# A change to a kernel

A Trainium2 kernel in raw Bass for eight cores. Each change is traced through the code before it is run; then its result is given, and at the end why.

## The inputs

From the reference program:

~~~python
kernel_name = 'mk_hybrid_d1_jaxref_r4_1b2991'
~~~

The reference program's inputs, by name, type and shape, before any split over the cores:

~~~text
L0_attn_a_x: float32 [2, 1024, 1024]
L0_attn_a_w_attn: float32 [3072, 1024]
L0_attn_a_w_proj: float32 [1024, 1024]
L0_attn_a_adapter_wte: float32 [10, 1024]
L0_attn_a_gating: float32 [1]
L0_attn_b_Wqk_w: float32 [256, 1024]
L0_attn_b_Wqk_b: float32 [256]
L0_attn_b_Wv_w: float32 [128, 1024]
L0_attn_b_Wv_b: float32 [128]
L0_attn_b_Wo_w: float32 [1024, 128]
L0_attn_b_Wo_b: float32 [1024]
L0_ffn_W_base: float32 [1024, 1024]
L0_ffn_b_base: float32 [1024]
L0_ffn_W_router: float32 [8, 1024]
L0_ffn_b_router: float32 [8]
L0_ffn_lora_A: float32 [8, 1024, 16]
L0_ffn_lora_B: float32 [8, 16, 1024]
~~~

## The kernel

This version passes the check below. Parts that the changes do not touch are left out, as marked.

~~~python
from contextlib import ExitStack
import concourse.bass as bass
from concourse import mybir
F32 = mybir.dt.float32
I32 = mybir.dt.int32
F32R = mybir.dt.float32r
BF16 = mybir.dt.bfloat16
ALU = mybir.AluOpType
ACT = mybir.ActivationFunctionType
AX = mybir.AxisListType
P = 128
NCORES = 8
BATCHES = 2
SHARE = NCORES // BATCHES
T = 1024
C = 1024
TT = T // P
CC = C // P
HALF = 512
OWN = T // SHARE
OT = OWN // P
NH, HD = 32, 32
G = NH * HD // P
# ... lines 24 to 29 left out
MASKED = -1e30
# ... lines 31 to 38 left out
JOBS = 11
Q0, Q1, K0, K1, KEYS_VALUES, V0, V1, SCORES0, SCORES1, TURN0, TURN1 = range(JOBS)
class Heads:
    def __init__(self):
        order = ((0, 1), (7, 1), (1, 1), (6, 1), (2, 1), (5, 1), (3, 1), (4, 1), (0, 0), (3, 0), (1, 0), (2, 0))
        self.main = [(t, max(t * P, h * HALF), (h + 1) * HALF) for t, h in order]
        order = ((2, 0), (4, 1), (5, 1), (6, 0), (7, 0), (7, 1), (6, 1), (3, 0), (1, 0), (4, 0), (0, 0), (5, 0))
        self.max = [(t, h * HALF, min((h + 1) * HALF, (t + 1) * P), t if h == 0 else 4 + t) for t, h in order]
        self.n = len(self.main)
        self.items = self.n + 1
        self.slots = 4 * self.n
# ... lines 50 to 56 stand in the diff
def build_program(nc, x_in, w_qkv, w_proj, adapter, gating, rope_cos, rope_sin, w_base, b_base, w_lora_in,
                  b_router, w_lora_out, wb_qkv, bb_qkv, wb_out, bb_out, own_share, own_rows, out):
    with ExitStack() as ctx:
        top = nc.sbuf_usable_end
        class Region:
            def __init__(self, start):
                self.at = start
            def __call__(self, name, shape, dtype):
# ... lines 65 to 67 left out
                t = nc.alloc_sbuf_tensor_at(name, shape, dtype, offset=self.at)
                self.at += (n + 31) // 32 * 32
                assert self.at <= top, (name, self.at, top)
                return t
            def split(self, name, shape):
                return [self(f"{name}_{s}", shape, F32R) for s in ("hi", "lo")]
        def sem(name):
            return ctx.enter_context(nc.semaphore(name))
        def scratch(name, shape):
            return nc.dram_tensor(name, shape, F32, kind="Internal").ap()
        def raw(ap):
            return ap.bitcast(F32)
# ... lines 80 to 86 stand in the diff
        gate = keep("gate", [P, 1], F32)
        b_rout = keep("b_rout", [P, NE], F32)
        b_qkv = keep("b_qkv", [P, 3], F32)
        share = keep("share", [P, SHARE], F32)
        rows = keep("rows", [P, OT], I32)
        xt = keep.split("xt", [P, CC, T])
        dense = Region(keep.at)
        X = dense("X", [P, TT, C], F32)
        over_w = dense.at
# ... lines 96 to 99 left out
        over_sp = Region(dense.at)
# ... lines 101 to 103 left out
        at_lb_raw = dense.at
        over_raw = Region(dense.at)
# ... lines 106 to 127 left out
        phl = att.split("prob", [P, HA.ring, HALF])
# ... lines 129 to 131 left out
        rot = att("rot", [P, T], F32)
        over_tables = att.at
        assert over_tables == over_w
        cos = att("cos", [P, T], F32)
        sin = att("sin", [P, T], F32)
        wq = [att.split(f"wq{p}", [P, CC, P]) for p in range(3)]
        wq_raw = att("wq_raw", [P, CC, P], F32)
        assert att.at == over_w + (2 * T + 7 * CC * P) * 4
        qst = att("qst", [98, 4, T], F32R)
        kst = att("kst", [98, 4, T], F32R)
# ... lines 142 to 150 left out
        src = [att.split(f"src{p}", [P, T]) for p in "qk"]
        turn = att("turn", [P, T], F32)
# ... lines 153 to 201 left out
        def aux(g, job):
# ... lines 203 to 209 left out
        c_set = sem("c_set")
        c_in, at_in, at_hi, at_lo = sem("c_in"), sem("at_in"), sem("at_hi"), sem("at_lo")
        akv_mm, akv_out, akv_tr = sem("akv_mm"), sem("akv_out"), sem("akv_tr")
# ... lines 213 to 220 left out
        class AttentionSems:
            def __init__(self, n):
                self.max_ready, self.max_used = sem(f"{n}max_ready"), sem(f"{n}max_used")
                self.m_ready, self.mh_done = sem(f"{n}m_ready"), sem(f"{n}mh_done")
                self.st_ready, self.exp_done = sem(f"{n}st_ready"), sem(f"{n}exp_done")
# ... lines 226 to 232 stand in the diff
                self.v_hi, self.v_lo, self.fill = sem(f"{n}v_hi"), sem(f"{n}v_lo"), sem(f"{n}fill")
                self.aug_in = [sem(f"{n}aug_in{i}") for i in range(2)]
                self.stk_in = [sem(f"{n}stk_in{i}") for i in range(4)]
        a_vt_in, y_added = sem("a_vt_in"), sem("y_added")
        SA = AttentionSems("a_")
# ... lines 238 to 250 left out
        turned, sin_done, cos_done, rope_done = sem("turned"), sem("sin_done"), sem("cos_done"), sem("rope_done")
# ... lines 252 to 260 left out
        class DenseSems:
            def __init__(self, n, parts):
                self.w_in = [sem(f"{n}w_in{i}") for i in range(parts)]
                self.w_hi, self.w_lo = sem(f"{n}w_hi"), sem(f"{n}w_lo")
# ... lines 265 to 277 left out
        def dve_norm_statistics(dve, i, t):
# ... lines 279 to 285 left out
            dve.tensor_scalar(rs[:, 0, t:t + 1], mv[:, t, 1:2], EPS, None, ALU.add).then_inc(ln_stat, 1)
        def dve_norm_scale(dve, i, t):
# ... lines 288 to 292 left out
            dve.scalar_tensor_tensor(out=tmp, in0=inv, scalar=inv, in1=var, op0=ALU.mult,
                                     op1=ALU.mult).then_inc(ln_scale, 1)
            dve.wait_ge(ln_scale, n + 2)
            dve.tensor_scalar(tmp, tmp, -0.5, 1.5, ALU.mult, ALU.add).then_inc(ln_scale, 1)
            dve.wait_ge(ln_scale, n + 3)
            dve.tensor_tensor(inv, inv, tmp, ALU.mult).then_inc(ln_scale, 1)
            dve.wait_ge(ln_scale, n + 4)
            if i == 0:
                dve.scalar_tensor_tensor(out=tmp, in0=mv[:, t, 0:1], scalar=-1.0, in1=inv, op0=ALU.mult,
                                         op1=ALU.mult).then_inc(ln_shift, 1)
# ... lines 303 to 305 left out
            dve.tensor_scalar(xn[:, t % 2, :], norm_from(i, t), mv[:, t, 0:1], inv,
                              ALU.subtract, ALU.mult).then_inc(ln_xn, 1)
        def dve_norm_lo(dve, i, t, alone):
            dve.wait_ge(ln_hi, TT * i + t + 1)
            dve.tensor_tensor(norm_to(i, 1, t), norm_bank(t, alone), raw(norm_to(i, 0, t)), ALU.subtract).then_inc(ln_lo, 1)
# ... lines 311 to 346 left out
        def sp_load_x(sp, source, parts=range(4)):
# ... lines 348 to 351 left out
        def sp_start(sp):
# ... lines 353 to 355 left out
            sp.dma_start(cos[:], rope_cos).then_inc(tab_in, 16)
# ... lines 357 to 360 left out
            sp.dma_start(share[:], own_share.broadcast_to([P, SHARE])).then_inc(c_in, 16)
            sp.dma_start(rows[:], own_rows).then_inc(c_in, 16)
            sp_a_weights(sp, 0, 1)
            sp_a_weights(sp, 0, 2)
# ... lines 365 to 382 stand in the diff
            for part in range(3):
                pool_a_weights_lo(pool, 0, part)
        def act_start(act):
            for t in range(TT + 2):
                act_norm_step(act, 0, t, alone=True)
                if t in FIRST_WEIGHTS_AT:
                    act_a_weights_hi(act, 0, FIRST_WEIGHTS_AT[t])
# ... lines 390 to 396 stand in the diff
                    dve.wait_ge(x_ld[t // 2], 16)
                dve_norm_step(dve, 0, t, alone=True)
# ... lines 399 to 405 stand in the diff
                pe_norm_step(pe, 0, t, alone=True)
                if t in EARLY_AT:
                    n = EARLY_AT.index(t)
                    if n == 0:
                        pe.wait_ge(ln_lo, TT // 2)
                    for o, a, x, start, stop in early_products[n * per_step:(n + 1) * per_step]:
                        if (n * per_step) % (3 * CC) == 0 and start:
                            pe.wait_ge(SA.w_lo, n * per_step // (3 * CC) + 1)
# ... lines 414 to 427 left out
        def pe_max(pe, g, v, first=False, last=False):
# ... lines 429 to 444 left out
            diag = k1 == (qt + 1) * P
            bank = max_bank(n)
            mm = pe.matmul(bank[:, 0:k1 - k0], qst[0:96, j % 4, qt * P:(qt + 1) * P], kst[0:96, j % 4, k0:k1],
                           start=True, stop=True)
            if diag:
                mm = pe.matmul(bank[:, k1 - k0 - P:k1 - k0], ident16[:], mask_max[:], start=False, stop=True,
                               skip_group_check=True)
            mm.then_inc(SA.max_ready, 1)
        def dve_max(dve, g, v, first=False, last=False):
# ... lines 454 to 457 left out
            if i == 1 and not (first and v == 1):
# ... lines 459 to 462 left out
                bank = max_bank(n)[0:TT, 0:P]
                dve.tensor_scalar(m_row[0][:, h % 2, :], bank, -1.0, None, ALU.mult).then_inc(SA.mh_done, 1)
                dve.wait_ge(SA.mh_done, hb + h + 1)
                dve.scalar_tensor_tensor(out=m_row[1][:, h % 2, :], in0=bank, scalar=-1.0,
                                         in1=raw(m_row[0][:, h % 2, :]), op0=ALU.mult,
                                         op1=ALU.subtract).then_inc(SA.max_used, 1)
# ... lines 469 to 475 left out
            if i == HA.n - 1:
                lo, n2 = 4, 4
                dve.wait_ge(SA.max_used, HA.items * hb + n + 1)
                dve.tensor_tensor(m_part[:, j % 2, lo:lo + n2], m_part[:, j % 2, lo:lo + n2],
                                  m_part[:, j % 2, 8:8 + n2], ALU.max).then_inc(SA.m_ready, 1)
        def sp_max_rows(sp, g, h, last=False):
            sp.wait_ge(SA.max_used, HA.items * (4 * g) + turn_index(h + 1, last) + 1)
            for s in range(2):
                sp.dma_start(raw(qst[96 + s:97 + s, h % 4, :]), raw(m_row[s][:, h % 2, :])).then_inc(SA.aug_in[h % 2], 16)
        def sp_stack(sp, g, h, first=False, parts=(0, 1)):
            rows = slice(h * HD, (h + 1) * HD)
            sp.wait_ge(SA.src_lo, rope_count(g, 2 * parts[-1] + 1))
            if not first:
                sp.wait_ge(SA.pv_done, HA.slots * (g - 1) + HA.n * (h + 1))
            for part in parts:
                stack, order = ((qst, (0, 1, 0)), (kst, (0, 0, 1)))[part]
                for i, s in enumerate(order):
                    sp.dma_start(raw(stack[32 * i:32 * i + HD, h, :]),
                                 raw(src[part][s][rows, :])).then_inc(SA.stk_in[h], 16)
        def pe_scores(pe, g, k, first=False):
            j, c = divmod(k, HA.n)
            u = HA.slots * (g) + k
            if c == 0:
                pe.wait_ge(SA.aug_in[j % 2], 32 * (2 * g + j // 2 + 1))
# ... lines 500 to 512 stand in the diff
            scores = main_bank(u)[:, 0:q1 - q0]
            act.wait_ge(SA.st_ready, u + 1)
            act.activation(scores, scores, ACT.Exp, scale=SCALE_A).then_inc(SA.exp_done, 1)
        def act_hi(act, g, k):
            kt, q0, q1 = HA.main[k % HA.n]
            u = HA.slots * g + k
            act.wait_ge(SA.exp_done, u + 1)
            if u >= HA.ring:
                act.wait_ge(SA.pv_done, u - HA.ring + 1)
            act.copy(phl[0][:, u % HA.ring, 0:q1 - q0], main_bank(u)[:, 0:q1 - q0]).then_inc(SA.hi_done, 1)
        def dve_lo(dve, g, k):
            kt, q0, q1 = HA.main[k % HA.n]
            u = HA.slots * g + k
# ... lines 526 to 531 stand in the diff
            if k < 0:
                g, k = g - 1, k + HA.slots
            j, c = divmod(k, HA.n)
# ... lines 535 to 541 stand in the diff
                pe.wait_ge(SA.y_in, y_index(g, j, half))
            for s in range(2):
                mm = pe.matmul(y_bank_a[:, q0 - half * HALF:q1 - half * HALF], vst[:, kt, value_slot(g, j), :],
                               phl[s][:, u % HA.ring, 0:q1 - q0], start=(kt == 0 and s == 0),
                               stop=True, skip_group_check=True)
# ... lines 547 to 549 left out
        def act_y(act, g, j, half):
            n = y_index(g, j, half)
            act.wait_ge(SA.pv_done, HA.slots * g + HA.n * j + HA.last[half] + 1)
# ... lines 553 to 555 left out
        def sp_y(sp, g, j, half):
            n = y_index(g, j, half)
            sp.wait_ge(SA.y_in, n + 1)
            if g and j == 0 and half == 1:
                sp.wait_ge(y_mul, g)
            heads, cols, at = slice(32 * j, 32 * j + 32), slice(half * HALF, (half + 1) * HALF), 32 * j + 16 * half
            sp.dma_start(y[heads, cols], y_out[0:32, n % 2, :]).then_inc(SA.y_rows[n % 2], 16)
            sp.dma_start(y_low[heads, cols], y_out[32:64, n % 2, :]).then_inc(SA.y_rows[n % 2], 16)
            sp.dma_start(d_col[at:at + 16, :], y_out[64:65, n % 2, :]).then_inc(SA.y_rows[n % 2], 16)
        def result_at(g, k):
            if k >= 0 and k in HA.result:
                return g, *HA.result[k]
            if g and k + HA.slots in HA.result:
                return g - 1, *HA.result[k + HA.slots]
# ... lines 570 to 578 left out
        PROJECT_AT = {Q0: range(41, 48), Q1: range(0, 7), K0: range(7, 14), K1: range(14, 21), V0: range(25, 30), V1: range(30, 35)}
        KEYS_VALUES_AT, TURN_KEYS_AT = range(21, 25), 26
        SCORES_AT, TURN_V_AT = (36, 37), (38, 39)
        COPY_OUT_AT = {0: Q0, 7: Q1, 14: K0, 21: K1, 30: V0, 35: V1}
        ADAPTER_EVICT, ADAPTER_OUT_AT = 25, (37, 38)
# ... lines 584 to 591 stand in the diff
        def proj_count(g, job):
            part = (Q0, Q1, K0, K1, V0, V1).index(job)
            return (part + 2) // 2 if g == 0 else 6 * g - 3 + part + 1
        def job_bank(g, job):
            return banks[:, 7, :] if (g, job) == (1, Q0) else aux(g, job)
        def pe_job(pe, g, job):
            part, half = {Q0: (0, 0), Q1: (0, 1), K0: (1, 0), K1: (1, 1), V0: (2, 0), V1: (2, 1)}[job]
            pe.wait_ge(SA.w_lo, 3 * g + part + 1)
            if (g, job) == (1, Q0):
                pe.wait_ge(a_vt_in, 2)
            elif part == 0:
                pe.wait_ge(SA.v_lo, 2 * (g - 1) + half + 1)
            elif part == 1:
                pe.wait_ge(SA.raw_in, rope_count(g, half))
            elif half == 0:
# ... lines 607 to 610 left out
            for c in range(CC):
                for a, x in PRODUCTS:
                    yield (job_bank(g, job), wq[part][a][:, c, :], xt[x][:, c, half * HALF:(half + 1) * HALF],
                           c == 0 and (a, x) == (0, 0), c == CC - 1 and (a, x) == PRODUCTS[-1])
        def pe_job_step(pe, products, slots, k):
            at, n = slots.index(k), len(slots)
            for _ in range(PROJECTION * at // n, PROJECTION * (at + 1) // n):
                o, a, x, start, stop = next(products)
                mm = pe.matmul(o, a, x, start=start, stop=stop)
                if stop:
                    mm.then_inc(SA.proj_done, 1)
        def pe_a_adapter(pe, g, half):
            pe.wait_ge(ak_in, g + 1)
            pe.wait_ge(SA.src_lo, rope_count(g, half) if g else 1)
# ... lines 625 to 629 left out
        def pe_a_adapter_keys_values(pe, g, step, steps):
# ... lines 631 to 637 left out
            for part, c in [divmod(i, CC) for i in range(step * n, (step + 1) * n)]:
# ... lines 639 to 641 left out
                if c == CC - 1:
                    mm.then_inc(akv_mm, 1)
        def act_a_adapter_keys_values(act, g):
            out = aux(g, KEYS_VALUES)
            act.wait_ge(akv_mm, 2 * g + 2)
# ... lines 647 to 656 left out
        def dve_a_adapter_keys_values(dve, g):
            dve.wait_ge(akv_tr, g + 1)
            dve.tensor_tensor(v_cur[:, 1, :], aux(g, KEYS_VALUES)[0:AK, P:2 * P], raw(v_cur[:, 0, :]),
                              ALU.subtract).then_inc(av_lo, 1)
# ... lines 661 to 671 left out
        def sp_a_adapter_values(sp, g):
            sp.wait_ge(av_lo, g + 1)
            sp.dma_start(av_dram[:, :, g * P:(g + 1) * P].rearrange("s k c -> k s c"), raw(v_cur[:])).then_inc(av_out, 16)
        def pe_a_values(pe, g, half):
            pe.wait_ge(a_vt_in, 2 * g + half + 1)
            pe.wait_ge(asc_in, 2 * g + half + 1)
            for t in range(TT // 2):
                cols = slice(half * HALF + t * P, half * HALF + (t + 1) * P)
                mm = pe.transpose(aux(g, TURN0 + half)[:, t * P:(t + 1) * P], vt[:, cols], ident[:])
            mm.then_inc(SA.aux, 1)
        def value_runs(g, half):
            first = value_slot(g, 0)
            n = min(4, VSLOTS - first)
            turned = aux(g, TURN0 + half).rearrange("p (t j d) -> p t j d", t=TT // 2, d=HD)
# ... lines 686 to 690 left out
        def act_a_values(act, g, half):
            act.wait_ge(SA.aux, 2 * g + half + 1)
            if g:
                act.wait_ge(SA.pv_done, HA.slots * (g - 1) + 3 * HA.n)
# ... lines 695 to 702 left out
        def act_a_copy_out(act, g, job):
            act.wait_ge(SA.proj_done, proj_count(g, job))
# ... lines 705 to 712 left out
            act.wait_ge(SA.src_lo, rope_count(g, job) - 2)
            half = job % 2
            act.copy(turn[:, half * HALF:(half + 1) * HALF], job_bank(g, job)).then_inc(SA.raw_in, 1)
        def act_a_adapter_out(act, g, half):
            act.wait_ge(asc_ready, 2 * g + half + 1)
            act.wait_ge(SA.src_lo, rope_count(g, 3))
            cols = slice(half * HALF, (half + 1) * HALF)
            act.copy(turn[0:4 * AK, cols], aux(g, SCORES0 + half)[0:4 * AK]).then_inc(asc_in, 1)
        def act_a_rope_hi(act, g, i):
            p, cols = i // 2, slice(i % 2 * HALF, (i % 2 + 1) * HALF)
            act.wait_ge(rope_done, rope_count(g, i))
            act.wait_ge(SA.stk_in[3], 96 * g)
            act.copy(src[p][0][:, cols], turn[:, cols]).then_inc(SA.src_hi, 1)
        def dve_a_rope(dve, g, i):
            n, cols = rope_count(g, i), slice(i % 2 * HALF, (i % 2 + 1) * HALF)
            dve.wait_ge(SA.raw_in, n)
            dve.wait_ge(rope_done, n - 2)
            dve.stream_shuffle(rot[:, cols], turn[:, cols], [(i + HD // 2) % HD for i in range(HD)]).then_inc(turned, 1)
            dve.wait_ge(turned, n)
            dve.tensor_tensor(rot[:, cols], rot[:, cols], sin[:, cols], ALU.mult).then_inc(sin_done, 1)
        def first_room(p):
            return slice(p * HALF, (p + 1) * HALF)
        def act_first_copy(act, p, half):
            if half:
                act.wait_ge(SA.proj_done, p + 1)
# ... lines 738 to 742 left out
        def act_first_hi(act, p, half):
            if half:
                act.wait_ge(rope_done, p + 1)
            else:
                act.wait_ge(early_dve, 4 * p + 4)
            act.copy(src[p][0][:, half * HALF:(half + 1) * HALF],
                     turn[:, first_room(p)]).then_inc(SA.src_hi if half else early_act, 1)
        def dve_first_rope(dve, p, half):
            copied = (SA.raw_in if half else early_act, p + 1)
            steps = [(early_dve, 4 * p + i) for i in range(1, 5)]
            if half:
                steps = [(later, p + 1) for later in (turned, cos_done, sin_done, rope_done)]
            x, x_turned, cols = turn[:, first_room(p)], rot[:, first_room(p)], slice(half * HALF, (half + 1) * HALF)
            dve.wait_ge(*copied)
            dve.stream_shuffle(x_turned, x, [(i + HD // 2) % HD for i in range(HD)]).then_inc(steps[0][0], 1)
            dve.wait_ge(*steps[0])
            dve.tensor_tensor(x, x, cos[:, cols], ALU.mult).then_inc(steps[1][0], 1)
            dve.tensor_tensor(x_turned, x_turned, sin[:, cols], ALU.mult).then_inc(steps[2][0], 1)
            dve.wait_ge(*steps[1])
            dve.wait_ge(*steps[2])
            dve.tensor_tensor(x, x, x_turned, ALU.add).then_inc(steps[3][0], 1)
        def dve_first_lo(dve, p, half):
            cols = slice(half * HALF, (half + 1) * HALF)
# ... lines 766 to 780 stand in the diff
                sp.wait_ge(SA.w_lo, n)
            sp.dma_start(wq_raw[:], w_qkv[g, p]).then_inc(SA.w_in, 16)
        def act_a_weights_hi(act, g, p):
            act.wait_ge(SA.w_in, 16 * (3 * g + p) + 16)
            act.copy(wq[p][0][:], wq_raw[:]).then_inc(SA.w_hi, 1)
# ... lines 786 to 801 stand in the diff
            sp.dma_start(rd_dram[g], r_col[:]).then_inc(rd_out, 16)
            sp.wait_ge(rd_out, 16 * n + 16)
            if last:
                sp.wait_ge(yt_out, 16 * n)
# ... lines 806 to 814 left out
        def a_result_add(eng, g):
            wait_y_rows(eng, g)
            eng.tensor_tensor(y[:], y[:], y_low[:], ALU.add).then_inc(y_added, 1)
        def a_result(eng, g):
            eng.wait_ge(rden_in, 64 * g + 64)
            eng.wait_ge(y_added, g + 1)
            eng.tensor_tensor(rden[:], y[:], rden[:], ALU.mult).then_inc(y_mul, 1)
# ... lines 822 to 825 left out
        def sp_a_adapter_store(sp, g):
            sp.wait_ge(asc_in, 2 * g + 2)
            sp.dma_start(asc_dram[4 * AK * g:4 * AK * (g + 1), :], turn[0:4 * AK, :]).then_inc(asc_out, 16)
# ... lines 829 to 856 left out
        def act_a_group(act, g, first, more):
            for k in range(HA.slots):
# ... lines 859 to 864 left out
                if more:
# ... lines 866 to 871 left out
                    if k in ADAPTER_OUT_AT:
                        act_a_adapter_out(act, g + 1, ADAPTER_OUT_AT.index(k))
                    if k in VALUES_AT:
                        act_a_values(act, g + 1, VALUES_AT.index(k))
                else:
                    act_adapter(act, k)
        def dve_a_group(dve, g, first, more):
            for k in range(HA.slots):
                dve_max(dve, g, k + HA.lead, first, last=not more)
# ... lines 881 to 883 left out
                if more:
                    if k in ROPE_DVE_AT:
                        dve_a_rope(dve, g + 1, ROPE_DVE_AT.index(k))
                    if k == ADAPTER_KEYS_DVE:
                        dve_a_adapter_keys_values(dve, g + 1)
                    if k in VALUES_AT:
                        dve_a_values(dve, g + 1, VALUES_AT.index(k))
                else:
# ... lines 892 to 914 stand in the diff
                    sp_adapter(sp, k)
                if k in WEIGHTS and more >= 2:
                    sp_a_weights(sp, g + 2, WEIGHTS.index(k))
                if k == STACKS[3]:
                    sp_stack(sp, g, 3, first)
                result = result_at(g, k - 1)
                if result:
                    sp_y(sp, *result)
                if k == DENOMINATORS and not first:
                    sp_a_result_denominators(sp, g - 1)
                if k == STORE and not first:
                    sp_a_result_store(sp, g - 1)
                if k in STACKS[:3] and more:
                    sp_stack(sp, g + 1, STACKS.index(k))
                if (k + 5) % HA.n == 0 and ((k + 5) // HA.n < 4 or more):
                    sp_max_rows(sp, g, (k + 5) // HA.n, last=not more)
                if k == ADAPTER_STORE and more:
# ... lines 932 to 955 left out
        def pe_a(pe):
            pe.wait_ge(ln_lo, TT * (1))
            for p in range(3):
                if p == 2:
                    pe.wait_ge(SA.w_lo, p + 1)
                for o, a, x, start, stop in pe_project(wq[p], halves=(1,) if p < 2 else (0, 1), out=FIRST_BANKS[p]):
                    mm = pe.matmul(o, a, x, start=start, stop=stop)
                mm.then_inc(SA.proj_done, 1)
            pe.wait_ge(at_lo, 1)
            pe.wait_ge(SA.fill, 2)
# ... lines 966 to 981 left out
        def act_a(act):
# ... lines 983 to 990 left out
            act.wait_ge(SA.proj_done, 3)
            for half in range(2):
                cols = slice(half * HALF, (half + 1) * HALF)
                act.copy(vt[:, cols], FIRST_BANKS[2][:, cols]).then_inc(a_vt_in, 1)
# ... lines 995 to 1001 left out
            act.wait_ge(SA.st_ready, HA.slots * G)
# ... lines 1003 to 1006 left out
        def dve_a(dve):
# ... lines 1008 to 1030 left out
            dve.tensor_tensor(xt[1][:, G - 1, :], y_sum[:, G - 1, :], raw(xt[0][:, G - 1, :]),
                              ALU.subtract).then_inc(ad_lo_last, 1)
# ... lines 1033 to 1045 left out
        def sp_adapter(sp, k):
            if k == 0:
                sp.wait_ge(SA.proj_done, proj_count(G - 1, V1))
# ... lines 1049 to 1052 left out
            if k in (9, 13, 16):
# ... lines 1054 to 1056 left out
                g3 = (9, 13, 16).index(k)
                for j in range(4):
                    r0 = (4 * g3 + j) * AK
                    for s in range(2):
                        sp.dma_start(raw(av[r0:r0 + AK, s, g3::3, HD * j:HD * j + HD]),
                                     v[:, s, g3::3, j, :]).then_inc(av_in, 16)
            if k == 20:
                sp.wait_ge(yt_out, 16 * (G - 1))
                for g in range(G - 1):
                    sp.dma_start(y_sum[:, g, :], yt_dram[g]).then_inc(ad_yin, 16)
            if k == 32:
# ... lines 1068 to 1074 stand in the diff
            sp.wait_ge(y_mul, G)
            sp_load_x(sp, x_in.rearrange("(t p) c -> p t c", p=P), (2, 3))
        def pe_adapter(pe, k):
            t = ad_tile(k)
# ... lines 1079 to 1113 left out
        def dve_adapter(dve, k):
            t = ad_tile(k, AD_MAX)
            if t is not None:
# ... lines 1117 to 1123 left out
                dve.tensor_tensor(e, scores, peak.unsqueeze(2).broadcast_to([P, NH, AK]), ALU.subtract).then_inc(ad_sub, 1)
            t = ad_tile(k, AD_SUM)
            if t is not None:
                e, total, inv = a_e[:, t % 2, :, :], *(a_s[:, t % 2, i, :] for i in (1, 2))
                dve.wait_ge(ad_exp, t + 1)
                dve.tensor_reduce(total, e, AX.X, ALU.add).then_inc(ad_sum, 1)
# ... lines 1130 to 1132 left out
                dve.scalar_tensor_tensor(out=e, in0=e, scalar=gate[:, 0:1], in1=inv.unsqueeze(2).broadcast_to([P, NH, AK]),
                                         op0=ALU.mult, op1=ALU.mult).then_inc(ad_p, 1)
# ... lines 1135 to 1145 left out
        def dve_adapter_y(dve, g, attended):
            dve.wait_ge(ad_mm, g + 1)
            dve.tensor_tensor(y_sum[:, g, :], av_banks(g), attended, ALU.add).then_inc(ad_y, 1)
# ... lines 1149 to 1175 left out
        def pool_adapter_zero(pool):
            for j in range(4):
                pool.wait_ge(SA.stk_in[j], 96 * G)
            pool.wait_ge(asc_out, 16 * G)
            pool.memset(raw(av[:]), 0.0).then_inc(av_zero, 1)
        def pool_adapter(pool, k):
            g = av_group(k, 3)
            if g is not None and g < G - 1:
                pool.wait_ge(ad_hi, g + 1)
                pool.tensor_tensor(xt[1][:, g, :], y_sum[:, g, :], raw(xt[0][:, g, :]), ALU.subtract).then_inc(ad_lo, 1)
        class Dense:
# ... lines 1187 to 1194 left out
            def bank(self, i):
# ... lines 1196 to 1207 left out
        def sp_dense_weights(sp, d, o, first=False):
            for q in range(d.parts):
                if not first:
                    sp.wait_ge(SD.w_lo, d.parts * (d.load_index(o) - 1) + q + 1)
                sp.dma_start(d.chunks(q), d.dram[o, :, 2 * q:2 * q + 2, :]).then_inc(SD.w_in[q], 16)
        def act_dense_weights(act, d, o, parts=range(4)):
            for q in parts:
                at_load = d.load_index(o)
                act.wait_ge(SD.w_in[q], 16 * at_load + 16)
# ... lines 1217 to 1221 left out
                act.copy(d.chunks(q, 0), d.chunks(q)).then_inc(SD.w_hi, 1)
        def dense_weights_lo(eng, d, o, parts=range(4)):
            for q in parts:
                eng.wait_ge(SD.w_hi, d.parts * d.load_index(o) + q + 1)
                eng.tensor_tensor(d.chunks(q, 1), d.chunks(q), raw(d.chunks(q, 0)), ALU.subtract).then_inc(SD.w_lo, 1)
# ... lines 1227 to 1233 left out
        def sp_ffn(sp):
            sp_dense_weights(sp, FFN, 0)
            sp_dense_weights(sp, FFN, 1)
            sp.wait_ge(SD.w_lo, 4 * (FFN.load_index(1) + 1))
# ... lines 1238 to 1243 left out
        def pool_ffn(pool):
            pool.wait_ge(f_in[2], 16)
            for t in range(TT):
                pool.wait_ge(ln_xn, TT + t + 1)
                pool.tensor_tensor(X[:, t, :], X[:, t, :], bias_row[:], ALU.add).then_inc(f_bias, 1)
# ... lines 1249 to 1254 left out
        def lora_lo(eng, i):
            (hi, lo), source = lora_weights[i]
            eng.wait_ge(f_hi, i + 1)
            eng.tensor_tensor(lo, source, raw(hi), ALU.subtract).then_inc(f_lo, 1)
# ... lines 1259 to 1289 left out
        def dve_routing(dve, f, tiles, z_bank):
            step = [0]
            def done(ins):
                step[0] += 1
                ins.then_inc(f_dve, 1)
                dve.wait_ge(f_dve, F_DVE * f + step[0])
# ... lines 1296 to 1333 left out
        def dve_weighted(dve, f, n, weights_bank):
            dve.wait_ge(f_wt, f + 1)
            dve.wait_ge(f_hsb, f + 1)
            dve.tensor_tensor(h_sb[:, 0:n], weights_bank, h_sb[:, 0:n], ALU.mult).then_inc(f_hw, 1)
            dve.wait_ge(f_hwhi, f + 1)
            dve.tensor_tensor(hw[1][:, 0:n], h_sb[:, 0:n], raw(hw[0][:, 0:n]), ALU.subtract).then_inc(f_hwlo, 1)
        def dve_dense(dve, d):
            n = 2 * TT
            for i in range(n):
# ... lines 1343 to 1347 left out
                for m in d.finished(i):
# ... lines 1349 to 1356 left out
                    dve.tensor_tensor(x, d.bank(m), x, ALU.add).then_inc(SD.added, 1)
# ... lines 1358 to 1366 left out
        def pe_lora_in(pe, f, x_t, n, first_bank):
            for bank, cols in lora_banks(first_bank, n, "logits"):
                pe.wait_ge(ln_lo, TT * (2 * f + 1) + cols.stop // P)
                for c in range(CC):
                    pe.matmul(bank[0:2 * NE], lg[:, c, :], x_t[0][:, c, cols], start=c == 0, stop=False, skip_group_check=True)
                    mm = pe.matmul(bank[0:NE], lg[:, c, 0:NE], x_t[1][:, c, cols], start=False, stop=c == CC - 1,
                                   skip_group_check=True)
# ... lines 1374 to 1399 left out
        def pe_dense(pe, d):
            n = 2 * TT
            for i in range(n):
# ... lines 1403 to 1409 left out
                if not d.ffn and i == 0:
                    pe.wait_ge(SA.lo_done, HA.slots * G)
                    for early in range(RING):
                        if early == 3:
                            pe.wait_ge(SA.y_in, 8 * G)
                        for c in range(CC - 1):
                            if early == 0 and c % 2 == 0:
                                pe.wait_ge(SD.w_lo, c // 2 + 1)
# ... lines 1418 to 1421 left out
                for q in range(d.parts):
                    if t == 0:
                        pe.wait_ge(SD.w_lo, d.parts * d.load_index(o) + q + 1)
# ... lines 1425 to 1472 left out
        def sp_b(sp):
            def stacks(pr):
                for head in (2 * pr, 2 * pr + 1):
                    rows_h = slice(head * HDB, (head + 1) * HDB)
                    for stack, source, order in ((k_stk, k_src, (0, 0, 1)), (q_stk, q_src, (0, 1, 0))):
                        for i, s in enumerate(order):
                            r0 = 64 * (head % 2) + i * HDB
                            sp.dma_start(raw(stack[r0:r0 + HDB, pr, :]), raw(source[s][rows_h, :])).then_inc(b_stk[pr], 16)
            def weights(q):
                if q >= 2:
                    sp.wait_ge(own_w_lo, q - 1)
                sp.dma_start(w0_raw[:, q % 2], w_base[0, :, 2 * q:2 * q + 2, :]).then_inc(SD.w_in[q], 16)
# ... lines 1485 to 1497 left out
        def pool_b(pool):
            pool.wait_ge(b_w_lo, 3)
            pool.memset(raw(v_stat[:]), 0.0).then_inc(b_v_0, 1)
# ... lines 1501 to 1506 left out
            for t in range(OT):
                pool.tensor_tensor(x_own[:, t, :], x_own[:, t, :], bo_row[:], ALU.add).then_inc(o_bias, 1)
# ... lines 1509 to 1626 left out
        def pe_b(pe):
# ... lines 1628 to 1639 left out
            for u in range(UNITS):
# ... lines 1641 to 1643 left out
                for h in range(2):
                    if u:
                        pe.wait_ge(b_lo, 2 * (u - 1) + h + 1)
                    for k in range(TT // 2):
                        kt = h * TT // 2 + k
# ... lines 1649 to 1845 left out
~~~

## The check

Each version is built for the chip and then run in the instruction-level simulator with its race detector on. The run must end, and the outputs must be finite and agree with the reference within bounds. A version can fail by a data race, a semaphore race, a deadlock, NaN or inf, wrong values, a read of memory that it has not written, or a refusal by the build. The simulator fills memory that was never written with NaN and refuses most reads of bytes that still belong to an earlier tile.

## Change 1, to the kernel above

~~~diff
--- before.py
+++ after.py
@@ -50,7 +50,7 @@
         self.lead = self.n + 6
         self.banks = 3
         self.ring = 4
-        self.lag = 2
+        self.lag = 3
         self.last = [max(i for i, c in enumerate(self.main) if c[1] // HALF == h) for h in range(2)]
         self.result = {self.n * j + self.last[h] + self.lag + 1: (j, h) for j in range(4) for h in (1, 0)}
 HA = Heads()
@@ -80,7 +80,6 @@
         keep = Region((nc.sbuf_base + 31) // 32 * 32)
         ident = keep("ident", [P, P], F32)
         ident16 = keep("ident16", [P, P], BF16)
-        mask_main = keep("mask_main", [P, P], BF16)
         mask_max = keep("mask_max", [P, P], BF16)
         at_raw = keep("at_raw", [P, CC, AK], F32)
         at = keep.split("at", [P, CC, AK])
@@ -226,7 +225,7 @@
                 self.hi_done, self.lo_done = sem(f"{n}hi_done"), sem(f"{n}lo_done")
                 self.pv_done, self.y_in = sem(f"{n}pv_done"), sem(f"{n}y_in")
                 self.y_rows = [sem(f"{n}y_rows{i}") for i in range(2)]
-                self.aux = sem(f"{n}aux")
+                self.aux, self.masked = sem(f"{n}aux"), sem(f"{n}masked")
                 self.w_in, self.w_hi, self.w_lo = sem(f"{n}w_in"), sem(f"{n}w_hi"), sem(f"{n}w_lo")
                 self.proj_done, self.raw_in = sem(f"{n}proj_done"), sem(f"{n}raw_in")
                 self.src_hi, self.src_lo = sem(f"{n}src_hi"), sem(f"{n}src_lo")
@@ -365,18 +364,15 @@
             sp.wait_ge(c_in, 80)
         def pool_start(pool):
             pool.memset(ident[:], 0.0).then_inc(c_set, 1)
-            pool.memset(mask_main[:], 0.0).then_inc(c_set, 1)
             pool.memset(mask_max[:], 0.0).then_inc(c_set, 1)
             pool.memset(raw(ak_cur[:]), 0.0).then_inc(c_set, 1)
-            pool.wait_ge(c_set, 4)
+            pool.wait_ge(c_set, 3)
             row_minus_column = dict(base=0, pattern=[[-1, P]], channel_multiplier=1)
             pool.affine_select(out=ident[:], in_=ident[:], compare_op=ALU.not_equal, fill=1.0,
                                **row_minus_column).then_inc(c_set, 1)
-            pool.affine_select(out=mask_main[:], in_=mask_main[:], compare_op=ALU.is_ge, fill=MASKED,
-                               base=0, pattern=[[1, P]], channel_multiplier=-1).then_inc(c_set, 1)
             pool.affine_select(out=mask_max[:], in_=mask_max[:], compare_op=ALU.is_ge, fill=MASKED,
                                **row_minus_column).then_inc(c_set, 1)
-            pool.wait_ge(c_set, 7)
+            pool.wait_ge(c_set, 5)
             pool.memset(raw(kst[96:98, :, :]), 1.0).then_inc(SA.fill, 1)
             pool.wait_ge(SA.fill, 1)
             pool.memset(raw(vst[:, :, :, 2 * HD:VROW]), 1.0).then_inc(SA.fill, 1)
@@ -390,7 +386,7 @@
             act.wait_ge(at_in, 16)
             act.copy(at[0][:], at_raw[:]).then_inc(at_hi, 1)
         def dve_start(dve):
-            dve.wait_ge(c_set, 7)
+            dve.wait_ge(c_set, 5)
             dve.tensor_copy(ident16[:], ident[:])
             for t in range(TT + 2):
                 if t < TT:
@@ -399,7 +395,7 @@
             dve.wait_ge(at_hi, 1)
             dve.tensor_tensor(at[1][:], at_raw[:], raw(at[0][:]), ALU.subtract).then_inc(at_lo, 1)
         def pe_start(pe):
-            pe.wait_ge(c_set, 7)
+            pe.wait_ge(c_set, 5)
             early_products = [mm for part in range(2) for mm in pe_project(wq[part], halves=(0,), out=FIRST_BANKS[part])]
             per_step = len(early_products) // len(EARLY_AT)
             for t in range(TT + 2):
@@ -500,13 +496,9 @@
             if u >= HA.banks:
                 pe.wait_ge(SA.lo_done, u - HA.banks + 1)
             kt, q0, q1 = HA.main[c]
-            diag = q0 == kt * P
             bank = main_bank(u)
-            mm = pe.matmul(bank[:, 0:q1 - q0], kst[:, j % 4, kt * P:(kt + 1) * P], qst[:, j % 4, q0:q1],
-                           start=True, stop=True)
-            if diag:
-                mm = pe.matmul(bank[:, 0:P], ident16[:], mask_main[:], start=False, stop=True, skip_group_check=True)
-            mm.then_inc(SA.st_ready, 1)
+            pe.matmul(bank[:, 0:q1 - q0], kst[:, j % 4, kt * P:(kt + 1) * P], qst[:, j % 4, q0:q1],
+                      start=True, stop=True).then_inc(SA.st_ready, 1)
         def act_exp(act, g, k):
             kt, q0, q1 = HA.main[k % HA.n]
             u = HA.slots * g + k
@@ -526,6 +518,20 @@
             dve.wait_ge(SA.hi_done, u + 1)
             dve.tensor_tensor(phl[1][:, u % HA.ring, 0:q1 - q0], main_bank(u)[:, 0:q1 - q0],
                               raw(phl[0][:, u % HA.ring, 0:q1 - q0]), ALU.subtract).then_inc(SA.lo_done, 1)
+        def masks_before(k):
+            return sum(HA.main[i % HA.n][0] * P == HA.main[i % HA.n][1] for i in range(k))
+        MASKS = masks_before(HA.slots)
+        def pool_mask(pool, g, k):
+            kt, q0, q1 = HA.main[k % HA.n]
+            u = HA.slots * g + k
+            if q0 != kt * P:
+                return
+            pool.wait_ge(SA.lo_done, u + 1)
+            for s in range(2):
+                diagonal = phl[s][:, u % HA.ring, 0:P]
+                last = pool.affine_select(out=diagonal, in_=raw(diagonal), compare_op=ALU.is_ge, fill=0.0,
+                                          base=0, pattern=[[1, P]], channel_multiplier=-1)
+            last.then_inc(SA.masked, 1)
         def value_slot(g, j):
             return (4 * g + j) % VSLOTS
         def pe_pv(pe, g, k):
@@ -535,7 +541,10 @@
             kt, q0, q1 = HA.main[c]
             half = q0 // HALF
             u = HA.slots * g + k
-            pe.wait_ge(SA.lo_done, u + 1)
+            if q0 == kt * P:
+                pe.wait_ge(SA.masked, MASKS * g + masks_before(k + 1))
+            else:
+                pe.wait_ge(SA.lo_done, u + 1)
             if k == 0:
                 pe.wait_ge(SA.v_lo, 2 * g + 2)
             if kt == 0 and y_index(g, j, half):
@@ -584,8 +593,11 @@
         ROPE_DVE_AT, ROPE_HI_AT = (1, 8, 15, 22), (4, 11, 18, 25)
         ADAPTER_KEYS_DVE, VALUES_AT = 27, (39, 40)
         RECIPROCALS = 6
-        WEIGHTS, STACKS = (16, 30, 36), (27, 29, 39, 1)
-        DENOMINATORS, STORE, ADAPTER_STORE = 4, 14, 41
+        ROPE_POOL_AT = ((2, 4, 6), (9, 11, 13), (16, 18, 20), (23, 25, 27))
+        ADAPTER_ZERO, RESULT_ADD, RESULT = 6, 8, 14
+        WEIGHTS_POOL_AT = ((21, 22, 24), (33, 34, 35), (42, 43, 44))
+        WEIGHTS, STACKS = (16, 27, 37), (27, 29, 39, 1)
+        DENOMINATORS, STORE, ADAPTER_STORE = 4, 18, 41
         PROJECTION = 3 * CC
         def rope_count(g, i):
             return (i + 1) // 2 if g == 0 else 4 * g - 2 + i + 1
@@ -766,15 +778,19 @@
             dve.wait_ge(*((SA.src_hi, p + 1) if half else (early_act, 3 + p)))
             dve.tensor_tensor(src[p][1][:, cols], turn[:, first_room(p)], raw(src[p][0][:, cols]),
                               ALU.subtract).then_inc(SA.src_lo if half else early_dve, 1)
-        def pool_a_rope(pool, g, i):
+        def pool_a_rope(pool, g, i, step):
             n, p, cols = rope_count(g, i), i // 2, slice(i % 2 * HALF, (i % 2 + 1) * HALF)
-            pool.wait_ge(turned, n)
-            pool.tensor_tensor(turn[:, cols], turn[:, cols], cos[:, cols], ALU.mult).then_inc(cos_done, 1)
-            pool.wait_ge(cos_done, n)
-            pool.wait_ge(sin_done, n)
-            pool.tensor_tensor(turn[:, cols], turn[:, cols], rot[:, cols], ALU.add).then_inc(rope_done, 1)
-            pool.wait_ge(SA.src_hi, n)
-            pool.tensor_tensor(src[p][1][:, cols], turn[:, cols], raw(src[p][0][:, cols]), ALU.subtract).then_inc(SA.src_lo, 1)
+            if step == 0:
+                pool.wait_ge(turned, n)
+                pool.tensor_tensor(turn[:, cols], turn[:, cols], cos[:, cols], ALU.mult).then_inc(cos_done, 1)
+            elif step == 1:
+                pool.wait_ge(cos_done, n)
+                pool.wait_ge(sin_done, n)
+                pool.tensor_tensor(turn[:, cols], turn[:, cols], rot[:, cols], ALU.add).then_inc(rope_done, 1)
+            else:
+                pool.wait_ge(SA.src_hi, n)
+                pool.tensor_tensor(src[p][1][:, cols], turn[:, cols], raw(src[p][0][:, cols]),
+                                   ALU.subtract).then_inc(SA.src_lo, 1)
         def sp_a_weights(sp, g, p, first=False):
             n = 3 * g + p
             if not first:
@@ -786,16 +802,22 @@
         def pool_a_weights_lo(pool, g, p):
             pool.wait_ge(SA.w_hi, 3 * g + p + 1)
             pool.tensor_tensor(wq[p][1][:], wq_raw[:], raw(wq[p][0][:]), ALU.subtract).then_inc(SA.w_lo, 1)
-        def pool_a_weights(pool, g, p, first=False):
+        def pool_a_weights(pool, g, p, steps=range(3)):
             n = 3 * g + p
-            pool.wait_ge(SA.w_in, 16 * n + 16)
-            if not first:
-                pool.wait_ge(SA.proj_done, proj_count(g - 1, (Q1, K1, V1)[p]))
-                if p:
-                    pool.wait_ge(akv_mm, 2 * (g - 1) + p)
-            pool.tensor_copy(wq[p][0][:], wq_raw[:]).then_inc(SA.w_hi, 1)
-            pool.wait_ge(SA.w_hi, n + 1)
-            pool.tensor_tensor(wq[p][1][:], wq_raw[:], raw(wq[p][0][:]), ALU.subtract).then_inc(SA.w_lo, 1)
+            for step in steps:
+                if step == 0:
+                    pool.wait_ge(SA.w_in, 16 * n + 16)
+                    pool.wait_ge(SA.proj_done, proj_count(g - 1, (Q1, K1, V1)[p]))
+                    if p:
+                        pool.wait_ge(akv_mm, 2 * (g - 1) + p)
+                    pool.tensor_copy(wq[p][0][:], wq_raw[:]).then_inc(SA.w_hi, 1)
+                    continue
+                if step == 1:
+                    pool.wait_ge(SA.w_hi, n + 1)
+                cols = slice((step - 1) * CC // 2, step * CC // 2)
+                lo = pool.tensor_tensor(wq[p][1][:, cols], wq_raw[:, cols], raw(wq[p][0][:, cols]), ALU.subtract)
+                if step == 2:
+                    lo.then_inc(SA.w_lo, 1)
         def sp_a_result_denominators(sp, g, last=False):
             n = g
             sp.wait_ge(r_done, n + 1)
@@ -892,23 +914,28 @@
                     dve_adapter(dve, k)
         def pool_a_group(pool, g, first, more):
             if not more:
-                a_result_add(pool, g - 1)
-                a_result(pool, g - 1)
-                pool_adapter_zero(pool)
                 for k in range(HA.slots):
+                    pool_mask(pool, g, k)
+                    if k == ADAPTER_ZERO:
+                        pool_adapter_zero(pool)
+                    if k == RESULT_ADD:
+                        a_result_add(pool, g - 1)
+                    if k == RESULT:
+                        a_result(pool, g - 1)
                     pool_adapter(pool, k)
                 return
-            pool_a_rope(pool, g + 1, 0)
-            if not first:
-                a_result_add(pool, g - 1)
-            pool_a_rope(pool, g + 1, 1)
-            if not first:
-                a_result(pool, g - 1)
-            for i in (2, 3):
-                pool_a_rope(pool, g + 1, i)
-            for p in range(3):
-                if more >= 2:
-                    pool_a_weights(pool, g + 2, p)
+            for k in range(HA.slots):
+                pool_mask(pool, g, k)
+                for i, at in enumerate(ROPE_POOL_AT):
+                    if k in at:
+                        pool_a_rope(pool, g + 1, i, at.index(k))
+                if k == RESULT_ADD and not first:
+                    a_result_add(pool, g - 1)
+                if k == RESULT and not first:
+                    a_result(pool, g - 1)
+                for p, at in enumerate(WEIGHTS_POOL_AT):
+                    if k in at and more >= 2:
+                        pool_a_weights(pool, g + 2, p, (at.index(k),))
         def sp_a_group(sp, g, first, more):
             for k in range(HA.slots):
                 if not more:
@@ -1068,7 +1095,8 @@
                 sp.wait_ge(rope_done, rope_count(G - 1, 3))
                 sp_dense_weights(sp, Dense("proj"), 0, first=True)
         def sp_adapter_last(sp):
-            sp_y(sp, G - 1, 3, 0)
+            for half in (1, 0):
+                sp_y(sp, G - 1, 3, half)
             sp_a_result_denominators(sp, G - 1, last=True)
             sp.wait_ge(SA.pv_done, HA.slots * G)
             sp_load_x(sp, x_in.rearrange("(t p) c -> p t c", p=P), (0, 1))
~~~

### Trace

1. Hunks, in order.
 - `lag` 2 to 3; `HA.result` keys follow it.
 - `mask_main` (256 B per partition) leaves `keep`.
 - New semaphore `SA.masked`.
 - `pool_start` loses one memset and one select; the `c_set` waits become 3 and 5 (Pool, DVE, PE).
 - `pe_scores` loses its mask matmul.
 - New `masks_before`, `MASKS`, `pool_mask` on `phl`.
 - `pe_pv` waits on `masked` for diagonal tiles.
 - New schedule constants; `WEIGHTS` (16, 27, 37), `STORE` 18.
 - `pool_a_rope` and `pool_a_weights` split into steps.
 - `pool_a_group` becomes a loop over `k`.
 - `sp_adapter_last` sends both halves.

2. Space and counts. `keep` shrinks by 256 B, a multiple of 32, so later regions shift together and asserts such as `assert over_tables == over_w` compare relative addresses. `c_set`: ident, mask_max and ak_cur give 3, two selects give 5. Every printed wait matches. `ident16` remains for `pe_max`. One semaphore is added; the total is not printed.

3. Does the new select keep the right elements? `phl` holds keys on partitions and queries along the columns. The old mask used `pattern=[[1, P]], channel_multiplier=-1` with `is_ge`, and so does the new one: column minus partition at least 0 is kept, the rest becomes 0.0. Columns `0:P` are the diagonal block because `q0 == kt * P`. The ones columns of `vst` form the denominator from the same masked `phl`. The sum is therefore right too.

4. Can unmasked exp values hurt? The row maximum still comes from masked scores, so an upper entry can give an exp above 1. An overflow would need a scaled excess near 88; normalized inputs and `SCALE_A` make that remote. Finite values are replaced by zero in both hi and lo.

5. Operand legality. Pool reads and writes only `phl`, which is in SBUF; the Trainium skill (PSUM) bars GpSimd from PSUM, and no PSUM operand appears. Output stays F32R, input is the `raw` view, in place with identical elements. The same form is used on `ident`.

6. Is the mask ordered with writers? `pool.wait_ge(SA.lo_done, u + 1)`: the DVE subtract itself waited on `hi_done`, so both halves are written. The two selects touch different tensors; only the second increments. Each Q7 core does its share in order and completion needs all eight, so `masked` covers both. The next writer, `act_hi` of u+4, waits `SA.pv_done, u - HA.ring + 1`, and that pv waited on `masked`. Closed.

7. Mask counts. Main order has diagonals at c = 1, 3, 5, 7, 8, 9, 10, 11: eight per head, `MASKS` = 32. First trip g=0, k=1: `masks_before(2)` = 1, Pool's first increment. Middle g=1, k=20 (c=8): 32 + 8 + 5 = 45, and Pool has done exactly 45 by then. Last k=47: 32g + 32. The k<0 adjustment precedes the use, so carried items use the old group.

8. Ring with lag 3. Scores of u need `lo_done` u-2, i.e. item u-3. Its hi needs pv of u-7. With pv(k-3) at step k that was issued at step u-4. No cycle, even with a few steps of score lookahead. The caller lines are left out.

9. Result positions. `last` is 7 for half 1 and 11 for half 0, so keys are 12j+11 and 12j+15. For j=3: 47 and 51. SP asks `result_at(g, k - 1)`: 47 is reached at k=0 of the next group through `k + HA.slots`, and 51 at k=4, placed before `DENOMINATORS` at 4 in the same iteration. In the last group SP reaches only 46, so both halves remain, and `for half in (1, 0)` sends them. ACT's call is left out; with `result_at(g, k)` 47 falls inside its loop.

10. Could SP wedge on `y_mul`? At k=12 the half-1 result of head 0 waits `y_mul, g`, issued by Pool at k=14. Pool needs lo_done through item 13, whose head 1 rows SP sent at k=7, and `rden_in`, sent at k=4. `RESULT_ADD` at 8 needs rows sent by k=4. Nothing Pool needs lies past SP's k=12. The store moved to 18, and the last group's `yt_out` wait is at 20.

11. Weights. SP k=27 waits p0's `w_lo` from Pool k=24; SP k=37 waits p1's from 35; Pool 42 needs the load issued at 37. Pool's `proj_done` waits: Q1 ends at 6, K1 at 20, V1 at 34, against 21, 33, 42. Q0 at 41 uses p0. Slices are 0:4 and 4:8 of CC, with one `w_lo` at the end; the engine's order covers the first half. A left-out caller using defaults still works.

12. Rope. DVE 1, Pool 2/4/6, ACT hi 4; then DVE 8, Pool 9/11/13, ACT 11, and so on. A tight point: at k=11 and 25, both diagonal, Pool waits `lo_done` of item k before issuing `rope_done`, which ACT at the same k awaits. This cycles if ACT issues `act_hi(k)` after its rope step or later. ACT's lines 859 to 864, ahead of `if more:`, are left out; they are the natural place for it. SP's stack at 27 needs Pool's step at 27, which needs item 27, head 2, sent at SP 19. That ends without a cycle.

13. Last group. `pool_adapter_zero` at 6 waits `stk_in` (last stack at SP 1) and `asc_out`. Its `av` loads are from SP 9. It now precedes the result add; whether `av` shares bytes with `y` or `rden` is in left-out lines. `pool_adapter` waits on `ad_hi`, whose ACT schedule is not printed; ACT may run about three steps ahead of the masks.

14. Weighing. No fault shows in the printed lines. The riskiest access is Pool's in-place write of `phl`, closed by the `lo_done` wait before it and `pe.wait_ge(SA.masked, ...)` after it. The remaining risk is a deadlock from ACT's unseen order at k=11 and 25. The forecast is a pass.

Verdict before the run: it passes the check (chance of passing: 79 in 100).

### Result

The version passed the check. It also gave the right result on a Trainium2 chip.

## Why change 1 passed

A near version deadlocked:

~~~text
DeadlockException: Deadlock detected!
simulate(): machine quiescent with 44 timeline(s) still parked — deadlock:
  core 0 I-13615: parked on SemWait { wait: SyncWait { sync_type: semaphore, id: 236, ant_name: Some("d_w_lo"), wait_mode: sem_ge_imm, wait_value: Some(3), wait_reg: None }, receive_overhead_ns: 29 }
  core 0 I-13633: 
~~~

From that version to this one:

~~~diff
--- before.py
+++ after.py
@@ -1096,5 +1096,6 @@
                 sp_dense_weights(sp, Dense("proj"), 0, first=True)
         def sp_adapter_last(sp):
-            sp_y(sp, G - 1, 3, 0)
+            for half in (1, 0):
+                sp_y(sp, G - 1, 3, half)
             sp_a_result_denominators(sp, G - 1, last=True)
             sp.wait_ge(SA.pv_done, HA.slots * G)
~~~

The easiest thing to miss was the drain of the last group. `HA.result` keys are `HA.n * j + last + lag + 1`. For head 3, with `last` 7 and 11, `lag` 3 gives 47 and 51; `lag` 2 gave 46 and 50. SP asks `result_at(g, k - 1)` for k up to 47, so it reaches 46 at most. A key of 47 is served at k=0 of the next group, and the last group has none. `for half in (1, 0)` now sends it, half 1 first, which matches the keys.

The near version sent only `sp_y(sp, G - 1, 3, 0)`. Head 3's half 1 was then never sent: three DMAs, 48 counts on one `SA.y_rows` semaphore, were missing. Waits on the full row count cannot be met, and SP likely stops behind them at `sp.wait_ge(r_done, n + 1)` in `sp_a_result_denominators`, ahead of its `y_mul` wait. The message shows a wait for `d_w_lo` at 3, which fits `pe.wait_ge(SD.w_lo, c // 2 + 1)` at c=4. That this wait is downstream of the missing rows is likely; the lines joining them are not printed. A `wait_ge` is met only if the `then_inc` counts it needs are issued.

The new mask is ordered too: `pool.wait_ge(SA.lo_done, u + 1)` before the writes, and `pe.wait_ge(SA.masked, MASKS * g + masks_before(k + 1))` before the reads.

The trace in hindsight. Step 9 decided it: keys 47 and 51, SP's limit 46, and the two-half drain are recounted and right. Steps 6 and 7 close the mask, with eight diagonals per head, `MASKS` 32 and 45 at g=1, k=20.

Step 5's "The same form is used on `ident`" is false: that select has an F32 output, no `raw` view, `ALU.not_equal` and fill 1.0. The run shows the new form builds.

Step 12's ACT order, step 13's shared bytes and lead, step 9's ACT call, step 10's `rden_in` send, and step 11's default caller rested on left-out lines; step 4's view that an overflow is remote was a guess. The pass settles that none of these broke the simulated run, and the chip gave the right result.

To carry over. When a software-pipeline lag grows, recompute which results fall past the last iteration of each engine's loop, and check that the final group's drain issues every one of them in order.
